# A change to a kernel

A Trainium2 kernel in raw Bass. Each change is traced through the code before it is run; then its result is given, and at the end why.

## The inputs

From the reference program:

~~~python
kernel_name = 'mk_decoder_postln_d2_seqx_r8_a4b3ad'
~~~

The reference program's inputs, by name, type and shape:

~~~text
x: float32 [16, 128, 256]
ctx_2048: float32 [16, 128, 256]
pos_BxS2: int32 [16, 128]
itok_BxS_4096_4607: int32 [16, 128]
L0_attn_cos: float32 [512, 16]
L0_attn_sin: float32 [512, 16]
L0_attn_Wq: float32 [256, 256]
L0_attn_Wk: float32 [256, 256]
L0_attn_Wv: float32 [256, 256]
L0_attn_Wo: float32 [256, 256]
L0_xattn_Wq: float32 [2048, 256]
L0_xattn_Wk: float32 [512, 256]
L0_xattn_Wv: float32 [512, 256]
L0_xattn_Wo: float32 [256, 2048]
L0_xattn_q_norm_w: float32 [128]
L0_xattn_k_norm_w: float32 [128]
L0_ffn_w_gate: float32 [1024, 256]
L0_ffn_w_up: float32 [1024, 256]
L0_ffn_w_down: float32 [256, 1024]
L0_ffn_ln_weight: float32 [1024]
L1_attn_W_in: float32 [1344, 256]
L1_attn_conv_w: float32 [768, 4]
L1_attn_dt_bias: float32 [64]
L1_attn_A_log: float32 [64]
L1_attn_D: float32 [64]
L1_attn_norm_w: float32 [512]
L1_attn_W_out: float32 [256, 512]
L1_xattn_ln_w: float32 [256]
L1_xattn_ln_b: float32 [256]
L1_xattn_wq: float32 [2048, 256]
L1_xattn_wq_scale: float32 []
L1_xattn_q_in_scale: float32 [256]
L1_xattn_wqx: float32 [2048, 256]
L1_xattn_wqx_scale: float32 []
L1_xattn_qx_in_scale: float32 [256]
L1_xattn_wk: float32 [1024, 256]
L1_xattn_wk_scale: float32 []
L1_xattn_k_in_scale: float32 [256]
L1_xattn_wv: float32 [1024, 256]
L1_xattn_wv_scale: float32 []
L1_xattn_v_in_scale: float32 [256]
L1_xattn_w_kv_x: float32 [2048, 256]
L1_xattn_qln_w: float32 [128]
L1_xattn_qln_b: float32 [128]
L1_xattn_kln_w: float32 [128]
L1_xattn_kln_b: float32 [128]
L1_xattn_qxln_w: float32 [128]
L1_xattn_qxln_b: float32 [128]
L1_xattn_kxln_w: float32 [128]
L1_xattn_kxln_b: float32 [128]
L1_xattn_wproj: float32 [256, 4096]
L1_xattn_proj_w_scale: float32 []
L1_xattn_proj_in_scale: float32 []
L1_xattn_proj_smooth: float32 [4096]
L1_ffn_weight: float32 [256, 256]
~~~

## The kernel

This version passes the check below. Parts that the changes do not touch are left out, as marked.

~~~python
import numpy as np
import concourse.bass as bass
from concourse import mybir
from contextlib import ExitStack
F32 = mybir.dt.float32
BF16 = mybir.dt.bfloat16
I32 = mybir.dt.int32
U16 = mybir.dt.uint16
ACT = mybir.ActivationFunctionType
ALU = mybir.AluOpType
AX = mybir.AxisListType
P = 128
B = 16
D = 256
# ... lines 15 to 17 left out
def now(m, u, k=1, j=0):
    return m * k + (u * k + j + 1)
# ... lines 20 to 45 left out
class Norm:
    def __init__(self, sp, env, U):
        self.U, self.env = U, env
        self.res = sp.sb("res", [P, U, D])
# ... lines 50 to 53 left out
        self.summed = sp.sem("residual_summed", U)
# ... lines 55 to 58 left out
        self.x_done = sp.sem("x_done", U)
    def vector_stats(self, dve, m, u):
        dve.wait_ge(self.summed, now(m, u))
        dve.bn_stats(self.st[:, u, :], self.res[:, u, :]).then_inc(self.stats, 1)
        dve.wait_ge(self.stats, now(m, u))
        dve.tensor_copy(self.pad[:], self.env.eps5[:])
        dve.bn_aggr(self.mv[:, u, :], self.st[:, u, :]).then_inc(self.aggr, 1)
        dve.wait_ge(self.aggr, now(m, u))
        dve.tensor_scalar(self.mv[:, u, 1:2], self.mv[:, u, 1:2], 1e-5, None, ALU.add).then_inc(self.eps_in, 1)
    def pool_rstd(self, pool, m, u):
        pool.wait_ge(self.eps_in, now(m, u))
        pool.tensor_tensor(self.rstd[:, u, :], self.mv[:, u, 1:2], self.env.mhalf[:, 0:1], ALU.pow)\
            .then_inc(self.rstd_done, 1)
    def vector_apply(self, dve, m, u):
        dve.wait_ge(self.rstd_done, now(m, u))
        dve.tensor_scalar(self.env.X[:, m + (u - self.U), :], self.res[:, u, :], self.mv[:, u, 0:1],
                          self.rstd[:, u, :], ALU.subtract, ALU.mult).then_inc(self.x_done, 1)
class Env:
    pass
def linear_attention(nc, env, dram):
# ... lines 79 to 81 left out
    with ExitStack() as ctx:
# ... lines 83 to 103 left out
        names = ("cur_in", "xT_ps", "xT_in", "proj_done", "low_done", "v_in", "exp_done", "qk_done", "kv_ps",
                 "qT_in", "kv_in", "num_ps", "den_eps", "den_inv", "att_done", "attT_ps", "attT_in", "y_ps")
        (cur_in, xT_ps, xT_in, proj_done, low_done, v_in, exp_done, qk_done, kv_ps, qT_in, kv_in, num_ps,
         den_eps, den_inv, att_done, attT_ps, attT_in, y_ps) = [sem(n, U) for n in names]
        norm = Norm(sp_, env, U)
        sp_.give_credits()
        slots = range(U)
        with nc.Block() as block:
# ... lines 112 to 117 left out
            def _(pool):
                pool.memset(vx[:], 1.0).then_inc(ones_in, 1)
                with pool.Fori(U, NB + U, U) as m:
                    for u in slots:
                        pool.wait_ge(norm.x_done, now(m, u) - U)
                        pool.tensor_copy(cur[:, u, :], env.X[:, m + (u - U), :]).then_inc(cur_in, 1)
                    for u in slots:
                        norm.pool_rstd(pool, m, u)
            @block.tensor
            def _(pe):
                pe.wait_ge(w_in, 48)
                pe.wait_ge(ones_in, 1)
                with pe.Fori(U, NB + U, U) as m:
# ... lines 131 to 136 left out
                    for u in slots:
                        pe.wait_ge(xT_in, now(m, u))
                        pe.wait_ge(norm.summed, now(m, u) - U)
# ... lines 140 to 168 left out
                    for u in slots:
# ... lines 170 to 173 left out
                        last.then_inc(y_ps, 1)
# ... lines 175 to 194 left out
            def _(dve):
                dve.wait_ge(w_in, 48)
                with dve.Fori(U, NB + U, U) as m:
# ... lines 198 to 219 left out
                    for u in slots:
                        dve.wait_ge(y_ps, now(m, u))
                        dve.tensor_tensor(norm.res[:, u, :], pC[u][:, 0:D], cur[:, u, :], ALU.add)\
                            .then_inc(norm.summed, 1)
                        norm.vector_stats(dve, m, u)
                    for u in slots:
                        norm.vector_apply(dve, m, u)
def cross_attention(nc, env, dram):
# ... lines 228 to 231 left out
    with ExitStack() as ctx:
# ... lines 233 to 260 left out
        pH, pP, pO, pY = ps("pH"), ps("pP"), ps("pO"), ps("pY")
        w_ready = sem("weights_ready")
        ctx_in = [sem("ctx_in0"), sem("ctx_in1")]
        s = {n: sem(n, 1) for n in ("cur_in", "xT_ps", "xT_in", "y_ps")}
# ... lines 265 to 272 left out
        norm = Norm(sp_, env, 1)
# ... lines 274 to 278 left out
        def presence(attend, front, back):
            return lambda j: back if j < 0 else attend if j < G else front
# ... lines 281 to 288 left out
        with nc.Block() as block:
# ... lines 290 to 301 left out
            def _(pool):
# ... lines 303 to 313 left out
                def steps(m, side, attend, front, back):
                    there = presence(attend, front, back)
                    for j in range(G):
                        if front and j == 0:
                            pool.wait_ge(s["xT_ps"], at(m, 0, 1))
                            pool.tensor_copy(cur[:], env.X[:, m, :]).then_inc(s["cur_in"], 1)
# ... lines 320 to 344 left out
                        if back and j == 2:
                            norm.pool_rstd(pool, m - 1, 0)
# ... lines 347 to 349 left out
            def _(pe):
# ... lines 351 to 363 left out
                def steps(m, side, attend, front, back):
                    there = presence(attend, front, back)
# ... lines 366 to 370 left out
                    for j in range(G):
# ... lines 372 to 427 left out
                        if there(j - 2):
                            n = (j - 2) % G
                            pe.wait_ge(a["o_in"], at(m, j - 2))
                            if n == 0:
                                pe.wait_ge(norm.summed, m)
                            for h in range(n * HG, (n + 1) * HG):
                                last = pe.matmul(pY[:, 0:D], oT[:, h, :], w_o[:, h, :],
                                                 start=(h == 0), stop=(h == G * HG - 1))
                            if n == G - 1:
                                last.then_inc(s["y_ps"], 1)
# ... lines 438 to 450 left out
            def _(act):
# ... lines 452 to 457 left out
                def steps(m, side, attend, front, back):
                    there = presence(attend, front, back)
# ... lines 460 to 500 left out
            def _(dve):
# ... lines 502 to 506 left out
                def steps(m, side, attend, front, back):
                    there = presence(attend, front, back)
                    for j in range(G):
                        if back and j == 2:
                            dve.wait_ge(s["y_ps"], at(m - 1, 0, 1))
                            dve.tensor_tensor(norm.res[:, 0, :], pY[:, 0:D], env.X[:, m - 2, :], ALU.add)\
                                .then_inc(norm.summed, 1)
# ... lines 514 to 522 left out
                        if there(j + 1):
                            i = (j + 1) % 2
                            for b in range(2):
                                dve.wait_ge(s_ps, at(m, 2 * (j + 1) + b, 2 * G))
                                last = dve.tensor_reduce(mx[:, i, 2 * b:2 * b + 2],
                                                         pS[b][:, :].rearrange("p (h k) -> p h k", h=2), AX.X, ALU.max)
# ... lines 529 to 555 left out
                        if back and j == 2:
                            norm.vector_stats(dve, m - 1, 0)
                        if back and j == 3:
                            norm.vector_apply(dve, m - 1, 0)
# ... lines 560 to 562 left out
def preparation(nc, env, dram):
# ... lines 564 to 568 left out
    with ExitStack() as ctx:
# ... lines 570 to 583 left out
        w_in, summed, totalled, step, ones_in = \
            sem("weights_in"), sem("summed"), sem("totalled"), sem("step"), sem("ones_in")
        flat = ang[:].rearrange("p b f -> p (b f)")
        with nc.Block() as block:
            @block.sync
            def _(sp):
# ... lines 590 to 593 left out
                sp.dma_start(env.X[:, 0:B, :], dram["x"].rearrange("b p d -> p b d")).then_inc(x_in, 16)
# ... lines 595 to 603 left out
            def _(pe):
                pe.wait_ge(ones_in, 1)
                pe.wait_ge(summed, 4)
                pe.matmul(total[:, 0:4], ones[:], sums[:], start=True, stop=True).then_inc(totalled, 1)
            @block.vector
            def _(dve):
# ... lines 610 to 622 left out
                    r = red[:, n, :]
                    link(dve.tensor_scalar(turns[:], flat, 1.0 / (2 * np.pi), shift, ALU.mult, ALU.add))
                    link(dve.tensor_scalar(turns[:], turns[:], MAGIC, -MAGIC, ALU.add, ALU.add))
                    link(dve.scalar_tensor_tensor(out=r, in0=turns[:], scalar=-HI, in1=flat,
                                                  op0=ALU.mult, op1=ALU.add))
                    link(dve.scalar_tensor_tensor(out=r, in0=turns[:], scalar=-MID, in1=r,
                                                  op0=ALU.mult, op1=ALU.add))
                    link(dve.scalar_tensor_tensor(out=r, in0=turns[:], scalar=-LO, in1=r,
                                                  op0=ALU.mult, op1=ALU.add))
                    link(dve.tensor_scalar(r, r, 2 * np.pi * shift, 3.1415925, ALU.add, ALU.min))
                    dve.tensor_scalar(r, r, -3.1415925, None, ALU.max).then_inc(reduced, 1)
                dve.wait_ge(w_in, 64)
                for n, raw in enumerate(raws):
                    dve.tensor_reduce(sums[:, n:n + 1], raw[:], AX.XY, ALU.add, apply_absolute_value=True)\
                        .then_inc(summed, 1)
                dve.wait_ge(totalled, 1)
                for n, (name, floor, raw) in enumerate(zip(names, floors, raws)):
                    ws = env.wscale[:, n:n + 1]
                    size = raw.shape[1] * raw.shape[2] * P
                    link(dve.tensor_scalar(ws, total[:, n:n + 1], 1.0 / size, floor, ALU.mult, ALU.max))
                    link(dve.reciprocal(inv[:, n:n + 1], ws))
                    link(dve.tensor_scalar(raw[:], raw[:], inv[:, n:n + 1], MAGIC, ALU.mult, ALU.add))
                    link(dve.tensor_scalar(raw[:], raw[:], -MAGIC, 1.0, ALU.add, ALU.min))
                    link(dve.tensor_scalar(env.tern[name][:], raw[:], -1.0, None, ALU.max))
                dve.wait_ge(x_in, 32)
                dve.tensor_copy(env.ident16[:], env.ident[:])
            @block.scalar
            def _(act):
                for n, (table, signs) in enumerate(((env.cos, (1.0, 1.0)), (env.sin, (1.0, -1.0)))):
                    act.wait_ge(reduced, n + 1)
                    for a, sign in enumerate(signs):
                        for kind in range(2):
                            act.activation(table[:, kind, :, a, :],
                                           red[:, n, :].rearrange("p (k b f) -> p k b f", k=2, b=B)[:, kind],
                                           ACT.Sin, scale=sign).then_inc(sines, 1)
                act.wait_ge(sines, 8)
def gated_mlp(nc, env, dram):
    I = 1024
    IT = I // P
    w_gate, w_up, w_down = env.tern["mlp_gate"], env.tern["mlp_up"], env.tern["mlp_down"]
    with ExitStack() as ctx:
        sp_ = Space(nc, ctx, "mlp")
        sb, ps, sem = sp_.sb, sp_.ps, sp_.sem
        lnw = sb("lnw", [P, I])
        amax = sb("amax", [P, 2])
        inv = sb("inv", [P, 2])
        scale = sb("scale", [P, 2])
        deq = sb("deq", [P, 3])
        rounded = sb("rounded", [P, D])
        xq = sb("xq", [P, D], BF16)
        xqT = sb("xqT", [P, D], BF16)
        gate = sb("gate", [P, I])
        hid = sb("hid", [P, I])
        junk = sb("junk", [P, I], BF16)
        hw = sb("hw", [P, I])
        ms = sb("ms", [P, 1])
        rms = sb("rms", [P, 1])
        hq = sb("hq", [P, I], BF16)
        hqT = sb("hqT", [P, I], BF16)
        pG = ps("pG", (P, I))
        pU = ps("pU", (P, I))
        pX, pH, pY = ps("pX"), ps("pH"), ps("pY")
        w_in = sem("weights_in")
        s = {n: sem(n, 1) for n in (
            "amax_done", "floor_done", "inv_done", "scale_done", "magic_added", "xq_done", "xqT_ps", "xqT_in",
            "gate_ps", "up_ps", "gate_done", "hid_done", "squared", "hw_done", "ms_eps", "rms_done", "hmax_done",
            "hfloor_done", "hinv_done", "hscale_done", "hmagic_added", "hq_done", "hqT_ps", "hqT_in", "y_ps")}
        norm = Norm(sp_, env, 1)
        sp_.give_credits()
        def sequences(eng, steps):
            steps(0, False, True, False)
            steps(1, True, True, False)
            with eng.Fori(2, B) as m:
                steps(m, True, True, True)
            steps(B, True, False, True)
            steps(B + 1, False, False, True)
        with nc.Block() as block:
            @block.sync
            def _(sp):
                sp.dma_start(lnw[:], dram["mlp_lnw"]).then_inc(w_in, 16)
# ... lines 703 to 708 stand in the diff
                        pool.wait_ge(s["squared"], now(m + 1, 0))
# ... lines 710 to 717 stand in the diff
            def _(pe):
                def steps(m, attend, front, back):
                    if front:
                        pe.wait_ge(s["xq_done"], now(m + 1, 0))
                        pe.wait_ge(s["xqT_in"], now(m, 0))
                        for k in range(KT):
                            last = pe.transpose(pX[:, :].bitcast(BF16)[:, k * P:(k + 1) * P],
                                                xq[:, k * P:(k + 1) * P], env.ident16[:])
                        last.then_inc(s["xqT_ps"], 1)
                        pe.wait_ge(s["xqT_in"], now(m + 1, 0))
                        pe.wait_ge(s["hid_done"], now(m, 0))
                        for w, bank, done in ((w_gate, pG, "gate_ps"), (w_up, pU, "up_ps")):
                            for n in range(2):
                                for k in range(KT):
                                    last = pe.matmul(bank[:, n * 512:(n + 1) * 512], xqT[:, k * P:(k + 1) * P],
                                                     w[:, k, n * 512:(n + 1) * 512],
                                                     start=(k == 0), stop=(k == KT - 1))
                            last.then_inc(s[done], 1)
                    if attend:
                        pe.wait_ge(s["hq_done"], now(m, 0))
                        pe.wait_ge(s["hqT_in"], now(m, 0) - 1)
                        for j in range(IT):
                            last = pe.transpose(pH[:, :].bitcast(BF16)[:, j * P:(j + 1) * P],
                                                hq[:, j * P:(j + 1) * P], env.ident16[:])
                        last.then_inc(s["hqT_ps"], 1)
                        pe.wait_ge(s["hqT_in"], now(m, 0))
                        pe.wait_ge(norm.summed, now(m, 0) - 1)
                        for j in range(IT):
                            last = pe.matmul(pY[:, 0:D], hqT[:, j * P:(j + 1) * P], w_down[:, j, :],
                                             start=(j == 0), stop=(j == IT - 1))
                        last.then_inc(s["y_ps"], 1)
                sequences(pe, steps)
            @block.scalar
            def _(act):
                def steps(m, attend, front, back):
                    if front:
                        act.wait_ge(s["xqT_ps"], now(m + 1, 0))
                        act.activation(xqT[:], pX[:, :].bitcast(BF16)[:, 0:D], ACT.Copy).then_inc(s["xqT_in"], 1)
                        act.wait_ge(s["gate_ps"], now(m + 1, 0))
                        act.activation(gate[:], pG[:, :], ACT.Silu, scale=deq[:, 0:1]).then_inc(s["gate_done"], 1)
                    if attend:
                        act.wait_ge(s["hqT_ps"], now(m, 0))
                        act.activation(hqT[:], pH[:, :].bitcast(BF16), ACT.Copy).then_inc(s["hqT_in"], 1)
                    if front:
                        act.wait_ge(s["hid_done"], now(m + 1, 0))
                        act.activation(junk[:], hid[:], ACT.Square, scale=1.0 / float(np.sqrt(I)), accum_out=ms[:])\
                            .then_inc(s["squared"], 1)
                sequences(act, steps)
            @block.vector
            def _(dve):
                def round_input(m):
                    x, am, iv, sc = env.X[:, m - 1, :], amax[:, 0:1], inv[:, 0:1], scale[:, 0:1]
                    dve.tensor_reduce(am, x, AX.X, ALU.max, apply_absolute_value=True).then_inc(s["amax_done"], 1)
                    dve.wait_ge(s["amax_done"], now(m, 0))
                    dve.tensor_scalar(am, am, 1e-5, None, ALU.max).then_inc(s["floor_done"], 1)
                    dve.wait_ge(s["floor_done"], now(m, 0))
                    dve.reciprocal(iv, am).then_inc(s["inv_done"], 1)
                    dve.tensor_scalar(deq[:, 0:2], env.wscale[:, 0:2], am, 1.0 / 127.0, ALU.mult, ALU.mult)
                    dve.wait_ge(s["inv_done"], now(m, 0))
                    dve.tensor_scalar(sc, iv, 127.0, None, ALU.mult).then_inc(s["scale_done"], 1)
                    dve.wait_ge(s["scale_done"], now(m, 0))
                    dve.tensor_scalar(rounded[:], x, sc, MAGIC, ALU.mult, ALU.add).then_inc(s["magic_added"], 1)
                    dve.wait_ge(s["magic_added"], now(m, 0))
                    dve.tensor_scalar(xq[:], rounded[:], -MAGIC, None, ALU.add).then_inc(s["xq_done"], 1)
                def round_hidden(m):
                    am, iv, sc = amax[:, 1:2], inv[:, 1:2], scale[:, 1:2]
                    dve.wait_ge(s["hw_done"], now(m, 0))
                    dve.tensor_reduce(am, hw[:], AX.X, ALU.max, apply_absolute_value=True).then_inc(s["hmax_done"], 1)
                    dve.wait_ge(s["rms_done"], now(m, 0))
                    dve.wait_ge(s["hmax_done"], now(m, 0))
                    dve.tensor_scalar(am, am, rms[:], 1e-5, ALU.mult, ALU.max).then_inc(s["hfloor_done"], 1)
                    dve.wait_ge(s["hfloor_done"], now(m, 0))
                    dve.reciprocal(iv, am).then_inc(s["hinv_done"], 1)
                    dve.tensor_scalar(deq[:, 2:3], env.wscale[:, 2:3], am, 1.0 / 127.0, ALU.mult, ALU.mult)
                    dve.wait_ge(s["hinv_done"], now(m, 0))
                    dve.tensor_scalar(sc, iv, rms[:], 127.0, ALU.mult, ALU.mult).then_inc(s["hscale_done"], 1)
                    dve.wait_ge(s["hscale_done"], now(m, 0))
                    dve.tensor_scalar(hw[:], hw[:], sc, MAGIC, ALU.mult, ALU.add).then_inc(s["hmagic_added"], 1)
                    dve.wait_ge(s["hmagic_added"], now(m, 0))
                    dve.tensor_scalar(hq[:], hw[:], -MAGIC, None, ALU.add).then_inc(s["hq_done"], 1)
                def steps(m, attend, front, back):
# ... lines 799 to 818 stand in the diff
    w = env.tern["out_w"]
    with ExitStack() as ctx:
        sp_ = Space(nc, ctx, "tl")
        sb, ps, sem = sp_.sb, sp_.ps, sp_.sem
        cur = sb("cur", [P, U, D])
        amax = sb("amax", [P, U, 1])
        inv = sb("inv", [P, U, 1])
        scale = sb("scale", [P, U, 1])
        deq = sb("deq", [P, U, 1])
        rounded = sb("rounded", [P, U, D])
        xq = sb("xq", [P, U, D], BF16)
        xqT = sb("xqT", [P, U, D], BF16)
        pX = [ps(f"pX{u}") for u in range(U)]
        pY = [ps(f"pY{u}") for u in range(U)]
        names = ("cur_in", "amax_done", "floor_done", "inv_done", "scale_done", "magic_added", "xq_done",
                 "xqT_ps", "xqT_in", "y_ps")
        (cur_in, amax_done, floor_done, inv_done, scale_done, magic_added, xq_done, xqT_ps, xqT_in, y_ps) = \
            [sem(n, U) for n in names]
        norm = Norm(sp_, env, U)
        sp_.give_credits()
        slots = range(U)
        with nc.Block() as block:
            @block.gpsimd
            def _(pool):
                with pool.Fori(U, NB + U, U) as m:
                    for u in slots:
                        pool.wait_ge(norm.summed, now(m, u) - U)
                        pool.tensor_copy(cur[:, u, :], env.X[:, m + (u - U), :]).then_inc(cur_in, 1)
                    for u in slots:
                        norm.pool_rstd(pool, m, u)
            @block.tensor
            def _(pe):
                with pe.Fori(U, NB + U, U) as m:
                    for u in slots:
                        pe.wait_ge(xq_done, now(m, u))
                        for k in range(KT):
                            last = pe.transpose(pX[u][:, :].bitcast(BF16)[:, k * P:(k + 1) * P],
                                                xq[:, u, k * P:(k + 1) * P], env.ident16[:])
                        last.then_inc(xqT_ps, 1)
                    for u in slots:
                        pe.wait_ge(xqT_in, now(m, u))
                        pe.wait_ge(norm.summed, now(m, u) - U)
                        for k in range(KT):
                            last = pe.matmul(pY[u][:, 0:D], xqT[:, u, k * P:(k + 1) * P], w[:, k, :],
                                             start=(k == 0), stop=(k == KT - 1))
                        last.then_inc(y_ps, 1)
            @block.scalar
            def _(act):
                with act.Fori(U, NB + U, U) as m:
                    for u in slots:
                        act.wait_ge(xqT_ps, now(m, u))
                        act.activation(xqT[:, u, :], pX[u][:, :].bitcast(BF16)[:, 0:D], ACT.Copy).then_inc(xqT_in, 1)
            @block.vector
            def _(dve):
                with dve.Fori(U, NB + U, U) as m:
                    for u in slots:
                        am, iv, sc = amax[:, u, :], inv[:, u, :], scale[:, u, :]
                        dve.wait_ge(cur_in, now(m, u))
                        dve.tensor_reduce(am, cur[:, u, :], AX.X, ALU.max, apply_absolute_value=True)\
                            .then_inc(amax_done, 1)
                        dve.wait_ge(amax_done, now(m, u))
                        dve.tensor_scalar(am, am, 1e-8, None, ALU.max).then_inc(floor_done, 1)
                        dve.wait_ge(floor_done, now(m, u))
                        dve.reciprocal(iv, am).then_inc(inv_done, 1)
                        dve.tensor_scalar(deq[:, u, :], env.wscale[:, 3:4], am, 1.0 / 127.0, ALU.mult, ALU.mult)
                        dve.wait_ge(inv_done, now(m, u))
                        dve.tensor_scalar(sc, iv, 127.0, None, ALU.mult).then_inc(scale_done, 1)
                        dve.wait_ge(scale_done, now(m, u))
                        dve.tensor_scalar(rounded[:, u, :], cur[:, u, :], sc, MAGIC, ALU.mult, ALU.add)\
                            .then_inc(magic_added, 1)
                        dve.wait_ge(magic_added, now(m, u))
                        dve.tensor_scalar(xq[:, u, :], rounded[:, u, :], -MAGIC, None, ALU.add).then_inc(xq_done, 1)
                    for u in slots:
                        dve.wait_ge(y_ps, now(m, u))
                        dve.scalar_tensor_tensor(out=norm.res[:, u, :], in0=pY[u][:, 0:D], scalar=deq[:, u, :],
                                                 in1=cur[:, u, :], op0=ALU.mult, op1=ALU.add).then_inc(norm.summed, 1)
                        norm.vector_stats(dve, m, u)
                    for u in slots:
                        norm.vector_apply(dve, m, u)
def state_space(nc, env, dram):
# ... lines 899 to 901 left out
    with ExitStack() as ctx:
# ... lines 903 to 943 left out
        pY, pO = ps("pY"), ps("pO")
# ... lines 945 to 955 left out
        norm = Norm(sp_, env, 1)
# ... lines 957 to 975 left out
        with nc.Block() as block:
# ... lines 977 to 987 left out
            def _(pool):
                def steps(m, side, attend, front):
# ... lines 990 to 1011 left out
                    if attend:
                        norm.pool_rstd(pool, m, 0)
# ... lines 1014 to 1017 left out
            def _(pe):
                def steps(m, side, attend, front):
# ... lines 1020 to 1079 left out
                    if attend:
                        pe.wait_ge(s["gated"], now(m, 0))
                        for k in range(HID // P):
                            last = pe.transpose(pY[:, k * P:(k + 1) * P], y[:, side, k * P:(k + 1) * P], env.ident[:])
                        last.then_inc(s["yT_ps"], 1)
                        pe.wait_ge(s["yT_in"], now(m, 0))
                        pe.wait_ge(norm.summed, now(m, 0) - 1)
# ... lines 1087 to 1093 left out
            def _(act):
                def steps(m, side, attend, front):
                    if front:
                        act.wait_ge(s["xT_ps"], now(m, 0))
                        act.activation(cur[:], env.X[:, m, :], ACT.Copy).then_inc(s["cur_in"], 1)
# ... lines 1099 to 1114 left out
                    if attend:
                        act.wait_ge(s["yT_ps"], now(m, 0))
                        act.activation(yT[:], pY[:, :], ACT.Copy).then_inc(s["yT_in"], 1)
# ... lines 1118 to 1125 left out
            def _(dve):
# ... lines 1127 to 1147 left out
                def steps(m, side, attend, front):
# ... lines 1149 to 1188 left out
                    if attend:
                        dve.wait_ge(s["o_ps"], now(m, 0))
                        dve.wait_ge(s["rms_done"], now(m, 0))
                        dve.scalar_tensor_tensor(out=norm.res[:, 0, :], in0=pO[:, 0:D], scalar=rms[:],
                                                 in1=env.X[:, m - 1, :], op0=ALU.mult, op1=ALU.add)\
                            .then_inc(norm.summed, 1)
                        norm.vector_stats(dve, m, 0)
                        norm.vector_apply(dve, m, 0)
# ... lines 1197 to 1206 left out
def fp8_attention(nc, env, dram):
# ... lines 1208 to 1212 left out
    with ExitStack() as ctx:
# ... lines 1214 to 1226 left out
        with ExitStack() as prep:
# ... lines 1228 to 1251 left out
            with nc.Block() as block:
# ... lines 1253 to 1284 left out
                def _(dve):
                    def chunk_mean(i):
                        n = centred[i]
                        dve.wait_ge(raw_in[n % BUFS], 16 * (n // BUFS + 1))
                        dve.tensor_reduce(mean[:, n, :], blocks(n), AX.X, ALU.add).then_inc(step, 1)
# ... lines 1290 to 1315 left out
                    for k in range(KT):
                        last = dve.tensor_reduce(mean[:, 20 + k, :], kx[:, k], AX.X, ALU.add)
# ... lines 1318 to 1357 left out
        pH, pP, pO, pY = ps("pH"), ps("pP"), ps("pO"), ps("pY")
        s = {n: sem(n, 1) for n in ("st0_done", "mv0_done", "eps0_done", "rs0_done", "xn_done", "xn_ps", "lnT_in",
                                    "xv_done", "xb_done", "xe_done", "xm_done", "x_added", "xq_done", "y_ps")}
# ... lines 1361 to 1367 left out
        norm = Norm(sp_, env, 1)
# ... lines 1369 to 1384 left out
        def presence(attend, front, back):
            return lambda j: back if j < 0 else attend if j < UNITS else front
        with nc.Block() as block:
# ... lines 1388 to 1399 left out
            def _(pool):
# ... lines 1401 to 1407 left out
                def steps(m, side, attend, front, back):
                    there = presence(attend, front, back)
                    for j in range(UNITS):
# ... lines 1411 to 1429 left out
                        if back and j == 4:
                            norm.pool_rstd(pool, m - 1, 0)
                sequences(pool, steps)
            @block.tensor
            def _(pe):
# ... lines 1435 to 1462 left out
                def steps(m, side, attend, front, back):
                    there = presence(attend, front, back)
                    for j in range(UNITS):
# ... lines 1466 to 1495 left out
                        if there(j - 4):
                            n = (j - 4) % UNITS
                            pe.wait_ge(a["cat"], at(m, j - 4))
                            if n == 0:
                                pe.wait_ge(norm.summed, m)
                            for i in range(2 * HG):
                                part, hd = i % 2, 4 * n + i // 2
                                last = pe.matmul(pY[:, 0:D], cat[:, hd, :], w_proj[:, part, hd, :],
                                                 start=(n == 0 and i == 0),
                                                 stop=(n == UNITS - 1 and i == 2 * HG - 1))
                            if n == UNITS - 1:
                                last.then_inc(s["y_ps"], 1)
# ... lines 1508 to 1539 left out
            def _(act):
# ... lines 1541 to 1550 left out
                def steps(m, side, attend, front, back):
                    there = presence(attend, front, back)
# ... lines 1553 to 1588 left out
            def _(dve):
                def magic_of(e, b):
                    return dve.tensor_scalar(e.bitcast(U16), b.bitcast(U16), 0x7F80, None, ALU.bitwise_and)
                def norm_input(m, j):
                    if j == 0:
                        dve.bn_stats(st0[:], env.X[:, m - 1, :]).then_inc(s["st0_done"], 1)
# ... lines 1595 to 1599 left out
                    if j == 1:
                        dve.wait_ge(s["rs0_done"], at(m, 0, 1))
                        dve.tensor_scalar(xn[:], env.X[:, m - 1, :], mv0[:, 0:1], rs0[:], ALU.subtract, ALU.mult)\
# ... lines 1603 to 1616 left out
                def steps(m, side, attend, front, back):
                    there = presence(attend, front, back)
                    for j in range(UNITS):
                        if back and j == 4:
                            dve.wait_ge(s["y_ps"], at(m - 1, 0, 1))
                            dve.scalar_tensor_tensor(out=norm.res[:, 0, :], in0=pY[:, 0:D], scalar=out_scale[:],
                                                     in1=env.X[:, m - 2, :], op0=ALU.mult, op1=ALU.add)\
                                .then_inc(norm.summed, 1)
                        if there(j + 1):
                            i = (j + 1) % 2
                            dve.wait_ge(a["s_ps"], at(m, j + 1))
                            dve.tensor_reduce(mx[:, i, :], four(pS[i]), AX.X, ALU.max).then_inc(a["max"], 1)
# ... lines 1629 to 1655 left out
                        if back and j == 4:
                            norm.vector_stats(dve, m - 1, 0)
# ... lines 1658 to 1675 left out
                        if back and j == 5:
                            norm.vector_apply(dve, m - 1, 0)
                sequences(dve, steps)
def program(nc, dram, out):
    env = Env()
    with ExitStack() as ctx:
        sp_ = Space(nc, ctx, "all")
        env.X = sp_.sb("X", [P, B + 1, D])
        env.ident = sp_.sb("ident", [P, P])
        env.mhalf = sp_.sb("minus_half", [P, 16])
        env.eps5 = sp_.sb("eps5", [P, 1])
        env.eps6 = sp_.sb("eps6", [P, 1])
        env.ident16 = sp_.sb("ident16", [P, P], BF16)
        env.wscale = sp_.sb("wscale", [P, 4])
        env.tern = {"out_w": sp_.sb("ternary_out_w", [P, KT, D], BF16)}
        env.eps128 = sp_.sb("eps128", [P, 16])
        env.eps5w = sp_.sb("eps5w", [P, 16])
        stored, env.xa_loaded = sp_.sem("stored"), sp_.sem("xa_weights_in")
# ... lines 1694 to 1709 left out
        with nc.Block() as block:
            @block.sync
            def _(sp):
                sp.dma_start(out.rearrange("b p d -> p b d"), env.X[:, 0:B, :]).then_inc(stored, 16)
# ... lines 1714 to 1785 left out
~~~

## The check

Each version is built for the chip and then run in the instruction-level simulator with its race detector on. The run must end, and the outputs must be finite and agree with the reference within bounds. A version can fail by a data race, a semaphore race, a deadlock, NaN or inf, wrong values, a read of memory that it has not written, or a refusal by the build. The simulator fills memory that was never written with NaN and refuses most reads of bytes that still belong to an earlier tile.

## Change 1, to the kernel above

~~~diff
--- before.py
+++ after.py
@@ -703,6 +703,8 @@
             @block.gpsimd
             def _(pool):
                 def steps(m, attend, front, back):
+                    if back:
+                        norm.pool_rstd(pool, m - 1, 0)
                     if front:
                         pool.wait_ge(s["hid_done"], now(m + 1, 0))
                         pool.tensor_tensor(hw[:], hid[:], lnw[:], ALU.mult).then_inc(s["hw_done"], 1)
@@ -710,8 +712,6 @@
                         pool.tensor_tensor(rms[:], ms[:], env.eps6[:, 0:1], ALU.add).then_inc(s["ms_eps"], 1)
                         pool.wait_ge(s["ms_eps"], now(m + 1, 0))
                         pool.tensor_tensor(rms[:], rms[:], env.mhalf[:, 0:1], ALU.pow).then_inc(s["rms_done"], 1)
-                    if attend:
-                        norm.pool_rstd(pool, m, 0)
                 pool.wait_ge(w_in, 16)
                 sequences(pool, steps)
             @block.tensor
@@ -799,20 +799,21 @@
                     if front:
                         round_input(m + 1)
                     if back:
-                        norm.vector_apply(dve, m - 1, 0)
+                        dve.wait_ge(s["y_ps"], now(m - 1, 0))
+                        dve.wait_ge(norm.x_done, now(m - 1, 0) - 1)
+                        dve.scalar_tensor_tensor(out=norm.res[:, 0, :], in0=pY[:, 0:D], scalar=deq[:, 2:3],
+                                                 in1=env.X[:, m - 2, :], op0=ALU.mult, op1=ALU.add)\
+                            .then_inc(norm.summed, 1)
+                        norm.vector_stats(dve, m - 1, 0)
                     if attend:
                         round_hidden(m)
+                    if back:
+                        norm.vector_apply(dve, m - 1, 0)
                     if front:
                         dve.wait_ge(s["up_ps"], now(m + 1, 0))
                         dve.wait_ge(s["gate_done"], now(m + 1, 0))
                         dve.scalar_tensor_tensor(out=hid[:], in0=pU[:, :], scalar=deq[:, 1:2],
                                                  in1=gate[:], op0=ALU.mult, op1=ALU.mult).then_inc(s["hid_done"], 1)
-                    if attend:
-                        dve.wait_ge(s["y_ps"], now(m, 0))
-                        dve.scalar_tensor_tensor(out=norm.res[:, 0, :], in0=pY[:, 0:D], scalar=deq[:, 2:3],
-                                                 in1=env.X[:, m - 1, :], op0=ALU.mult, op1=ALU.add)\
-                            .then_inc(norm.summed, 1)
-                        norm.vector_stats(dve, m, 0)
                 sequences(dve, steps)
 def ternary_linear(nc, env, dram):
     U = 2
~~~

### Trace

1. The diff, hunk by hunk.
 - Pool: `norm.pool_rstd` leaves the end of `if attend` (index m) for the head of `steps` under `if back` (index m-1). It touches `rstd`, `mv`, `eps_in` and `rstd_done`.
 - Vector, upper part: under `if back`, the y_ps wait, a new `x_done` wait, the residual sum (`res`, `pY`, `deq[:, 2:3]`, `X[:, m-2]`) and `vector_stats(m-1)` now stand before `round_hidden(m)`. `vector_apply(m-1)` moves behind it.
 - Vector, lower part: the residual and stats at index m are removed from the end of `if attend`, and the y_ps(m) wait goes with them.

2. Item indices. `now(m, 0)` is m+1. With one credit per semaphore, a semaphore holds m+1 after item m. `sequences` runs these trips:
 - step 0: front 1
 - step 1: attend 1, front 2
 - step 2: attend 2, front 3, back 1
 - step 15: attend 15, front 16, back 14
 - step 16: attend 16, back 15
 - step 17: back 16

 Each item 1 to 16 gets exactly one residual, one rstd and one apply. Step 2 waits y_ps >= 2, which is item 1. Step 17 waits y_ps >= 17, which is item 16.

3. Does the residual use the right data? The removed form at item m read `X[:, m - 1, :]`; at item m-1 that is `X[:, m-2]`. `vector_apply(m-1)` writes `X[:, (m-1) + (0-1)]`, also m-2, later in the same step. `round_input(m+1)` reads `X[:, m]`, another row. In step 2 the rows are 0 and 2; in step 17 the row is 15. All are in range, and no row is overwritten before its residual reads it.

4. Is `deq[:, 2:3]` still that of item m-1? `round_hidden(m-1)` wrote it in step m-1. The next write is in `round_hidden(m)`, printed after the residual and stats of step m. Old and new therefore pair the same scale with the same `pY`. On completion: after the deq write, DVE waits `hscale_done` and `hmagic_added` from later DVE instructions. The residual also waits y_ps(m-1), which PE raises only after `hq_done`. The Trainium skill states that VectorE is a strict FIFO but that this does not make a same-engine read-after-write visible; the semaphore chain here supplies the visibility. Overwriting too early is excluded too, since `vector_stats` waits `summed` before `round_hidden(m)` begins.

5. Can `res`, `mv` or `rstd` be overwritten while apply(m-2) still reads them? The new line `dve.wait_ge(norm.x_done, now(m - 1, 0) - 1)` asks for m-1, the value after apply(m-2). In step 2 it asks for 1, the credit. In step 3 it asks for 2, the credit plus apply(1) of step 2. Lines 20 to 45, with `give_credits`, are left out. The printed linear attention needs the same credit: its pool's first wait there is `x_done >= now(m, u) - U`, before any apply. In the mlp, `Norm(sp_, env, 1)` stands before `sp_.give_credits()`. So the wait is met, and it covers `res` and `mv`. `rstd` is written by Pool only after `eps_in(m-1)`, which follows that wait.

6. Within `vector_stats(m-1)`: `summed >= m` precedes `bn_stats`, `stats` precedes `bn_aggr`, and `aggr` precedes the eps add. Pool reads `mv[:, 1:2]` after `eps_in`. The apply waits `rstd_done >= m`. `round_hidden(m)` in between writes `amax`, `inv`, `scale`, `deq`, `hw` and `hq`, none of them a Norm buffer.

7. `pY`: does PE start item m while DVE reads item m-1? PE has `pe.wait_ge(norm.summed, now(m, 0) - 1)`, that is summed >= m, the value after residual m-1. The bank is held until the read completes. `pX`, `pG`, `pU` and `pH` are separate tensors.

8. The removed wait y_ps(m) at the end of step m also held back later DVE writes. Which ones ran under it?
 - `xq` (round_input m+2, step m+1): PE's transposes of item m+1 precede `up_ps(m+1)`, which the hid instruction of step m awaits.
 - `deq[:, 0:2]`: ScalarE's Silu reads column 0, and DVE waits `gate_done(m+1)` in step m. Column 1 is read by DVE's own hid, issued before the `amax_done` and `floor_done` instructions that `round_input` waits for ahead of this write.
 - `hq`: rewritten by `round_hidden(m+1)` in step m+1, now behind the back block's wait for y_ps(m), hence behind PE's transposes of `hq(m)`. Step 1 writes it first with no reader before it.
 - `hid`: written in step m after `round_hidden(m)` waited `hw_done(m)` and `rms_done(m)`. The latter follows `squared(m)`, so both readers are finished.

9. Pool's side. `hw(m+1)` and `rms(m+1)` are written after `hid_done(m+1)`, raised by a DVE instruction behind every `round_hidden(m)` read. In steps 2 to 15 a wait on `rstd_done` and the apply also stand between. The moved `pool_rstd` has `rms` work as neighbour but shares no buffer with it that either writes, and its operands are all SBUF.

10. Deadlock? DVE step m needs y_ps(m-1). PE raises it in step m-1 after `hq_done(m-1)` and `hqT_in(m-1)`, both available from step m-1. Pool step m needs `eps_in(m-1)`, which DVE raises before `round_hidden(m)`. `round_hidden(m)` needs `hw_done(m)` and `rms_done(m)` from Pool step m-1, already past. DVE's apply needs `rstd_done(m-1)`, Pool's first act in step m. Pool's front then needs `hid_done(m+1)`, which comes after the apply. PE's front in step m needs `xq_done(m+1)` from `round_input`, before any new wait, and `hid_done(m)` from step m-1. No cycle forms. Step 16 has no front; step 17 has Pool waiting `eps_in(16)` and DVE supplying it.

11. Could a wait be met by a wrong increment? y_ps(m) cannot rise before DVE passes y_ps(m-1), because `hq_done(m)` comes later. `eps_in(m)` cannot rise before apply(m-1), which needs Pool's `rstd_done(m-1)`. `summed(m)` needs y_ps(m), past PE's wait. `x_done` is raised by DVE alone apart from the credit, and apply(m-1) follows its wait. `hq_done(m+1)` follows y_ps(m), after PE consumed `hq_done(m)`.

12. Legality: the residual has one PSUM input and one SBUF input with an SBUF scalar, as in the removed form. `X[:, m - 2, :]` with a loop register appears in the cross attention. No space is added.

13. Weighing: no fault emerged. The riskiest access is the residual write into `res` and the stats write into `mv`, against the previous apply; the added `x_done` wait closes it. The `hq` rewrite, with its old wait removed, is closed by the y_ps wait at the head of the back block. The forecast is a pass, the remaining doubt lying in the unseen credit code.

Verdict before the run: it passes the check (chance of passing: 94 in 100).

### Result

The version passed the check.

## Why change 1 passed

A near version failed with a data race:

~~~text
RaceCondition: Single-core race (core 0)
WRITE(mlp_res) without proper synchronization with prior op READ(mlp_res) which is DVE instruction #1451, but this WRITE is only synchronized with DVE instructions through #1450.
[cut]
~~~

From that version to this one:

~~~diff
--- before.py
+++ after.py
@@ -801,4 +801,5 @@
                     if back:
                         dve.wait_ge(s["y_ps"], now(m - 1, 0))
+                        dve.wait_ge(norm.x_done, now(m - 1, 0) - 1)
                         dve.scalar_tensor_tensor(out=norm.res[:, 0, :], in0=pY[:, 0:D], scalar=deq[:, 2:3],
                                                  in1=env.X[:, m - 2, :], op0=ALU.mult, op1=ALU.add)\
~~~

The new order leaves one reuse of `norm.res` thin. `norm.vector_apply(dve, m - 1, 0)` now follows `round_hidden(m)`, so apply(m-2) of step m-1 reads `res` after `hq_done(m-1)` was issued. The residual of step m overwrites `res` behind `dve.wait_ge(s["y_ps"], now(m - 1, 0))`, but `y_ps(m-1)` descends from that `hq_done` and so does not cover the apply. That fits the message: synchronised only through #1450, likely the `hq` instruction, while the reader is #1451, likely the apply.

In steps 3 to 15, `round_input(m + 1)` waits on later Vector increments and so covers the apply. Steps 16 and 17 have no front. Step 16, residual 15 against apply 14, is therefore likely the first race; the message prints no step.

The added `dve.wait_ge(norm.x_done, now(m - 1, 0) - 1)` asks for 15 in step 16 and 16 in step 17, the values after apply(14) and apply(15) on top of one credit. In the earlier kernel apply(m-1) stood before `round_hidden(m)`, so `y_ps(m)` covered it.

The deciding rule, that a wait on one Vector increment covers instructions only up to that one, comes from the message. The race on a chip is not run.

The trace in hindsight. The forecast was right, and step 5 decided it: the `x_done` wait orders the new `res` write after apply(m-2). The step did not notice that only steps 16 and 17, without `round_input`, depend on it for `res`. Steps 5 and 11 rested on the left-out `give_credits` code for the one credit in step 2; the pass settles in the simulator that the wait is met. It also settles there the deadlock and wait-order doubts of steps 10 and 11. Nothing is settled about the chip.

To carry over. When a consumer is moved behind the instruction whose semaphore used to cover it, check the next overwrite of its buffer on every trip, the last ones included, where a skipped block such as `round_input` takes its waits away.
